# A change to a kernel

A Trainium2 kernel in raw Bass. Each change is traced through the code before it is run; then its result is given, and at the end why.

## The inputs

From the reference program:

~~~python
kernel_name = 'mk_cond_seq_d4_seqx_r4_5c7849'
~~~

The reference program's inputs, by name, type and shape:

~~~text
x: float32 [16, 256, 256]
cond_1024: float32 [16, 256]
mask_BxSxSx11_ik0: int32 [16, 256, 256, 11]
L0_cond_Wm: float32 [256, 1536]
L0_cond_bm: float32 [1536]
L0_cond_Lam_re: float32 [64]
L0_cond_Lam_im: float32 [64]
L0_cond_B_re: float32 [64, 256]
L0_cond_B_im: float32 [64, 256]
L0_cond_C_re: float32 [256, 64]
L0_cond_C_im: float32 [256, 64]
L0_cond_D_diag: float32 [256]
L0_cond_log_step: float32 [64]
L0_cond_Wc: float32 [256, 512]
L0_cond_bc: float32 [512]
L0_cond_W1: float32 [256, 1024]
L0_cond_b1: float32 [1024]
L0_cond_W2: float32 [1024, 256]
L0_cond_b2: float32 [256]
L1_cond_W_self: float32 [256, 512]
L1_cond_b_self: float32 [256]
L1_cond_w_bias: float32 [11]
L1_cond_b_bias: float32 []
L1_cond_Wq: float32 [2, 256, 256]
L1_cond_bq: float32 [2, 256]
L1_cond_Wk: float32 [2, 256, 256]
L1_cond_bk: float32 [2, 256]
L1_cond_Wout: float32 [2, 16, 16, 256]
L1_cond_bout: float32 [2, 256]
L2_cond_ada_w: float32 [256, 1536]
L2_cond_ada_b: float32 [1536]
L2_cond_ssm_w1: float32 [256, 256]
L2_cond_ssm_b1: float32 [256]
L2_cond_ssm_w2: float32 [256, 256]
L2_cond_ssm_b2: float32 [256]
L2_cond_ff_w1: float32 [256, 512]
L2_cond_ff_b1: float32 [512]
L2_cond_ff_w2: float32 [512, 256]
L2_cond_ff_b2: float32 [256]
L3_cond_norm1_w: float32 [256]
L3_cond_film1_w: float32 [256, 512]
L3_cond_film1_b: float32 [512]
L3_cond_q_w: float32 [256, 256]
L3_cond_q_b: float32 [256]
L3_cond_k_w: float32 [256, 256]
L3_cond_k_b: float32 [256]
L3_cond_v_w: float32 [256, 256]
L3_cond_v_b: float32 [256]
L3_cond_proj_w: float32 [256, 256]
L3_cond_proj_b: float32 [256]
L3_cond_norm2_w: float32 [256]
L3_cond_film2_w: float32 [256, 512]
L3_cond_film2_b: float32 [512]
L3_cond_mlp_w1: float32 [256, 1024]
L3_cond_mlp_b1: float32 [1024]
L3_cond_mlp_w2: float32 [1024, 256]
L3_cond_mlp_b2: float32 [256]
~~~

## The kernel

This version passes the check below. Parts that the changes do not touch are left out, as marked.

~~~python
from contextlib import ExitStack
import numpy as np
import concourse.bass as bass
from concourse import mybir
ALU = mybir.AluOpType
# ... lines 6 to 11 stand in the diff
B = 16
NTOK = 256
T = NTOK // P
D = 256
K = D // P
STATES = 64
HEADS, DH, NONGT, LABELS = 16, 16, 20, 11
HPC = 4
# ... lines 20 to 31 left out
MOD = {name: K * n for n, name in enumerate(MOD0 + MOD2 + MOD3)}
NMOD = K * len(MOD)
NMOD0, NMOD2, NMOD3 = K * len(MOD0), K * len(MOD2), K * len(MOD3)
# ... lines 35 to 41 left out
for _name, _n in [("bout0", D), ("bout1", D), ("proj_b", D), ("mlp_b2", D), ("w_bias", LABELS), ("b_bias", 1)]:
    ROWS[_name] = sum(n for _, n in ROWS.values()), _n
NROWS = sum(n for _, n in ROWS.values())
BIASED = ["ff0", "ssm", "ff2"]
GATES = ["s5", "ff0", "ssm", "ff2"]
MLPS = {
    "ff0": (1024, ACT.Gelu_apprx_tanh, "layer", 1e-5),
    "ssm": (256, ACT.Gelu, "layer", 1e-6),
# ... lines 50 to 55 stand in the diff
FIRST, TURNS = 3, 5
LAST = FIRST + 2 * TURNS
def build_program(nc, A, out):
    with ExitStack() as ctx:
        def sb(name, shape, dt=F32):
            return ctx.enter_context(nc.sbuf_tensor(name, shape, dt))
        def sem(name):
            return ctx.enter_context(nc.semaphore(name))
        PS = [ctx.enter_context(nc.psum_tensor(f"bank{i}", [P, 512], F32)) for i in range(8)]
# ... lines 65 to 68 left out
        cols = sb("cols", [P, NCOLS])
        rows = sb("rows", [P, NROWS])
        mod = sb("mod", [P, NMOD, B])
        MS = sb("MS", [P, len(NORMED), K, B])
        MH = sb("MH", [P, len(NORMED), K, B])
        one_ff = sb("one_ff", [P, K, B])
# ... lines 75 to 83 stand in the diff
        cosT = sb("cosT", [P, NTOK])
        sinT = sb("sinT", [P, NTOK])
        decay = sb("decay", [P, NTOK])
# ... lines 87 to 94 stand in the diff
        w_att = sb("w_att", [P, K, 4 * D])
        w_vp = sb("w_vp", [P, K, D])
        att_row = sb("att_row", [P, D])
        bout = sb("bout", [P, D])
        stats = sb("stats", [P, 2, T, 6])
        mv = sb("mv", [P, 2, 6, T])
# ... lines 101 to 103 left out
        xn = sb("xn", [P, 2, T, D])
        hT = sb("hT", [P, 2, K, NTOK])
        gT = sb("gT", [P, 2, 8, NTOK])
        upd = sb("upd", [P, 2, T, D])
        gates = sb("gates", [P, 2, 2, D])
        exT = sb("exT", [P, 2, T, NTOK])
# ... lines 110 to 119 stand in the diff
        zc = gT[:, :, 4, :]
        zs = gT[:, :, 5, :]
# ... lines 122 to 130 stand in the diff
        lab = carve(4 * NONGT)
        cbias = [carve(4 * NONGT).rearrange("p (d t m) -> p d t m", d=2, t=T) for _ in range(2)]
        sfA = carve(K * NTOK).rearrange("p (k n) -> p k n", k=K)
        sfT = [exT[:, i, :, :] for i in range(2)]
        kvrep = carve(K * HPC * NONGT).rearrange("p (k h m) -> p k h m", k=K, h=HPC)
        KB = [carve(4 * HPK * NONGT).rearrange("p (g h m) -> p g h m", g=4, h=HPK) for _ in range(2)]
        VB = [carve(2 * D)[0:HPC * NONGT, :].rearrange("p (d n) -> p d n", d=2) for _ in range(2)]
        sco = [carve(2 * HEADS * NONGT).rearrange("p (g m) -> p g m", m=NONGT) for _ in range(T)]
        prb = [carve(2 * HEADS * NONGT).rearrange("p (g m) -> p g m", m=NONGT) for _ in range(T)]
# ... lines 140 to 146 stand in the diff
        head_mask = sb("head_mask", [P, HPK, NONGT])
        v_mask = sb("v_mask", [HPC * NONGT, HPC, DH])
        qT = gT[:, :, 0:2, :]
        kT = gT[:, :, 2:4, :]
        vp = gT[:, :, 4:6, :]
        ex = gT[:, :, 6:8, :]
        amax = sb("amax", [P, 2, T])
# ... lines 154 to 166 stand in the diff
        act_setup = sem("act_setup")
        silu_ready = sem("silu_ready")
        mod0_psum = sem("mod0_psum")
        mod0_ready = sem("mod0_ready")
        s5_in_ready = sem("s5_in_ready")
        s5_inT_psum = sem("s5_inT_psum")
        s5_ready = sem("s5_ready")
        mod23_psum = sem("mod23_psum")
        gates0_ready = sem("gates0_ready")
        gates2_ready = sem("gates2_ready")
        gates_stored = sem("gates_stored")
        gates2_stored = sem("gates2_stored")
        stored = sem("stored")
        S = {}
        for n in ORDER:
# ... lines 182 to 190 left out
            S[n] = {k: sem(f"{n}_{k}") for k in names}
        gate_loaded = [sem(f"gate_loaded_{i}") for i in range(2)]
        adj_loaded = [sem(f"adj_loaded_{i}") for i in range(2)]
        stats_done, aggr_done, var_ready, rstd_ready, xn_ready = (
            sem(k) for k in ("stats_done", "aggr_done", "var_ready", "rstd_ready", "xn_ready"))
        for n in ("s5", "ff3"):
            S[n]["upd_ready"] = S[n]["out_read"]
        S["att"]["x_ready"] = S["att"]["out_read"]
# ... lines 199 to 208 stand in the diff
        ws_psum = sem("ws_psum")
        ws_ready = sem("ws_ready")
        block = ctx.enter_context(nc.Block())
        def prev(n):
            return S[ORDER[ORDER.index(n) - 1]]
        def wait_x(eng, n, b):
            if n == "s5":
                if isinstance(b, int) and b < 2:
                    eng.wait_ge(L["x0"], 16)
                else:
                    eng.wait_ge(L["x"], 16 * (B // 2 - 1))
            else:
                eng.wait_ge(prev(n)["x_ready"], b + 1)
        def steps(eng, one):
            for b in range(FIRST):
                one(b, b % 2)
            with eng.Fori(0, TURNS) as i:
                for j in range(2):
                    one(i * 2 + (FIRST + j), (FIRST + j) % 2)
            for b in range(LAST, B):
                one(b, b % 2)
        def hid_bank(banks, par, j):
            return j if banks == 4 else banks * par + j
        def loads(b, par):
# ... lines 233 to 242 stand in the diff
                sp.dma_start(dst, src).then_inc(s, 16)
# ... lines 244 to 266 stand in the diff
                        sp.wait_ge(S[n]["x_ready"], b - 1)
# ... lines 268 to 273 stand in the diff
              .then_inc(gates_stored, 16)
            sp.wait_ge(gates_stored, 16)
            load_gate("s5", 0)
            sp.wait_ge(gates2_ready, 1)
            sp.dma_start(gate_dram[:, 4 * D:8 * D], gate_rows[:, 2:4, :, :].rearrange("b g a d -> b (g a d)"))\
              .then_inc(gates2_stored, 16)
            def load_adj(b, par):
                if after(b, 2):
# ... lines 282 to 300 stand in the diff
                if isinstance(b, int):
                    sp.dma_start(ov[:, 2 * b:2 * b + 2, :], X[:, 2 * b:2 * b + 2, :]).then_inc(stored, 16)
                else:
                    sp.dma_start(ov[:, bass.ds(b * 2, 2), :], X[:, bass.ds(b * 2, 2), :]).then_inc(stored, 16)
            steps(sp, store)
            sp.wait_ge(stored, 16 * B)
        @block.gpsimd
        def _(pool):
# ... lines 309 to 317 left out
            pool.affine_select(out=head_mask[:, :, :], in_=head_mask[:, :, :], compare_op=ALU.is_ge, fill=0.0, base=0,
                               pattern=[[-DH, HPK], [0, NONGT]], channel_multiplier=1).then_inc(const_step, 1)
            pool.affine_select(out=v_mask[:, :, :], in_=v_mask[:, :, :], compare_op=ALU.is_ge, fill=0.0, base=0,
                               pattern=[[-NONGT, HPC], [0, DH]], channel_multiplier=1).then_inc(const_step, 1)
# ... lines 322 to 337 left out
            def s5_step(b, par):
                pool.wait_ge(s5["bu_ready"], 2 * (b + 1))
                pool.tensor_tensor(wrot[:, par, :], bu[:, par, 0, :], bu[:, par, 1, :], ALU.add)\
                    .then_inc(s5["rot_ready"], 1)
                pool.wait_ge(s5["scan_ready"], b + 1)
# ... lines 343 to 358 stand in the diff
                        gat_step(b, par)
                steps(pool, one)
                if follow:
                    begin(follow)
                if n in BIASED:
                    add_bias(n, B - 1, (B - 1) % 2)
            def gat_shift(b, t):
                pool.wait_ge(ga["smax_done"], T * b + (t + 1))
                pool.tensor_tensor(sco[t], sco[t], smax[t].unsqueeze(2).broadcast_to([P, 2 * HEADS, NONGT]),
                                   ALU.subtract).then_inc(ga["s_shifted"], 1)
            def gat_weights(b, t):
                pool.wait_ge(ga["srec_done"], T * b + (t + 1))
                pool.tensor_tensor(prb[t], prb[t], srec[t].unsqueeze(2).broadcast_to([P, 2 * HEADS, NONGT]),
                                   ALU.mult).then_inc(ga["w_ready"], 1)
# ... lines 373 to 381 left out
        def _(act):
            act.wait_ge(L["small"], 16 * 5)
            act.activation(sc[:, 0:1], col("log_step"), ACT.Exp).then_inc(act_setup, 1)
            act.wait_ge(setup_step, 1)
            act.activation(sc[:, 2:3], sc[:, 1:2], ACT.Exp).then_inc(act_setup, 1)
            act.activation(sig[:, :, :], cond[:, :, :], ACT.Exp, scale=-1.0).then_inc(silu_ready, 1)
# ... lines 388 to 390 left out
            def modulate(n, b, par):
                s, j = S[n], NORMED.index(n)
                act.wait_ge(s["xT_psum"], b + 1)
                if after(b, 2):
                    act.wait_ge(s5["bu_psum"], b - 1)
                for k in range(K):
# ... lines 397 to 405 stand in the diff
                    act.wait_ge(s["hid_psum"], b * banks + (j + 1))
                    bank = PS[2 + hid_bank(banks, par, j)]
                    for i in range(2):
# ... lines 409 to 414 stand in the diff
                    act.wait_ge(prev("gat")["xT_psum"], B)
                if after(b, 2):
                    act.wait_ge(S["gat"]["xT_psum"], b - 1)
                    act.wait_ge(ga["nz_ready"], b - 1)
                for t in range(T):
                    act.activation(xn[:, par, t, :], X[:, bass.ds(b * 2 + t, 1), :].rearrange("p o d -> p (o d)"),
                                   ACT.Copy, accum_out=rsum[:, par, t:t + 1]).then_inc(ga["xs_ready"], 1)
            def gat_xT(b, par):
                act.wait_ge(S["gat"]["xT_psum"], b + 1)
                if after(b, 2):
                    act.wait_ge(ga["sf_psum"], b - 1)
                act.activation(hT[:, par, :, :].rearrange("p k n -> p (k n)"), PS[0][:, :], ACT.Copy)\
                    .then_inc(S["gat"]["hT_ready"], 1)
            def gat_self(b, par):
# ... lines 429 to 431 left out
                for k in range(K):
                    act.activation(sfA[:, k, :], PS[2][:, k * NTOK:(k + 1) * NTOK], ACT.Identity,
                                   bias=col("b_self", k)).then_inc(ga["sfA_ready"], 1)
            def gat_q(b, par):
                if after(b, 2):
                    act.wait_ge(ga["s_psum"], T * (b - 1))
                for d in range(2):
                    act.wait_ge(ga["q_psum"], 2 * b + (d + 1))
                    for k in range(K):
                        act.activation(QT[par][:, d, k, :], PS[3 - d][:, k * NTOK:(k + 1) * NTOK], ACT.Identity,
                                       bias=col("bq", 2 * d + k)).then_inc(ga["q_ready"], 1)
            def gat_exp(b, par, t):
                act.wait_ge(ga["s_shifted"], T * b + (t + 1))
                if after(b, 1):
                    act.wait_ge(ga["wT_psum"], 4 * b)
                act.activation(prb[t], sco[t], ACT.Exp).then_inc(ga["exp_done"], 1)
            def gat_wT(b, par, t):
                if after(b, 1) and t == 0:
                    act.wait_ge(S["gat"]["out_psum"], b)
                for d in range(2):
                    act.wait_ge(ga["wT_psum"], 4 * b + (2 * t + d + 1))
                    act.activation(wT[0:HPC * NONGT, t, d, :], PS[7 - 7 * d][0:HPC * NONGT, :], ACT.Copy)\
                        .then_inc(ga["wT_ready"], 1)
            def att_qk(b, par):
                for m, (ready, psum, dst, bank, bias) in enumerate(
                        ((at["q_ready"], at["q_psum"], qT, PS[2], "q_b"), (at["k_ready"], at["k_psum"], kT, PS[3], "k_b"))):
                    act.wait_ge(psum, b + 1)
                    if after(b, 2) and m == 0:
                        act.wait_ge(at["s_psum"], b - 1)
                    for k in range(K):
                        act.activation(dst[:, par, k, :], bank[:, k * NTOK:(k + 1) * NTOK], ACT.Identity,
                                       bias=col(bias, k)).then_inc(ready, 1)
            def att_exp(b, par):
                act.wait_ge(at["nmax_done"], b + 1)
                if after(b, 2):
                    act.wait_ge(at["exT_psum"], b - 1)
                    act.wait_ge(at["arec_done"], b - 1)
                for t in range(T):
                    act.activation(ex[:, par, t, :], PS[4][:, t * NTOK:(t + 1) * NTOK], ACT.Exp,
                                   bias=nmax[:, par, t:t + 1], scale=D ** -0.5, accum_out=asum[:, par, t:t + 1])\
                        .then_inc(at["exp_done"], 1)
            def begin(n):
# ... lines 474 to 481 stand in the diff
            def phase(n, follow):
                if n == "gat":
                    gat_xT(1, 1)
                    gat_copy(2, 0)
                    gat_self(0, 0)
                    gat_q(0, 0)
                if n == "att":
                    att_qk(0, 0)
# ... lines 490 to 497 stand in the diff
                        if before_end(b, 2):
                            gat_xT(b + 2, par)
                        gat_exp(b, par, 0)
                        gat_exp(b, par, 1)
                        if before_end(b, 1):
                            gat_q(b + 1, 1 - par)
                        if before_end(b, 3):
# ... lines 505 to 518 left out
        def _(pe):
# ... lines 520 to 531 left out
            pe.wait_ge(L["small"], 16 * 5)
            pe.wait_ge(L["wmod0"], 16)
# ... lines 534 to 540 left out
            def transposes(n, b, par):
                s = S[n]
                if n == "gat":
                    pe.wait_ge(ga["xs_ready"], T * (b + 1))
                    bank = PS[0]
                    if after(b, 1):
                        pe.wait_ge(s["hT_ready"], b)
                    if after(b, 3):
                        pe.wait_ge(ga["wT_ready"], 4 * (b - 2))
                else:
                    pe.wait_ge(xn_ready, T * (nth(n, b) + 1))
                    bank = PS[par]
                    if n == "att" and after(b, 2):
                        pe.wait_ge(at["exT_ready"], b - 1)
                    if prev(n) is S["gat"] and not after(b, 1):
                        pe.wait_ge(ga["wT_ready"], 4 * B)
# ... lines 557 to 560 left out
                tr.then_inc(s["xT_psum"], 1)
            def gat_zero_rows(b, par):
                pe.wait_ge(ga["nz_ready"], b + 1)
# ... lines 564 to 568 left out
                mm.then_inc(ga["nz_psum"], 1)
# ... lines 570 to 575 left out
            def s5_in_mm(b, par):
                s = S["s5"]
                pe.wait_ge(s["hT_ready"], K * (b + 1))
                if after(b, 2):
                    pe.wait_ge(s5["bu_ready"], 2 * (b - 1))
                bank = out_bank("s5", b, par)
# ... lines 582 to 588 left out
            def s5_out_mm(b, par):
                bank = PS[6 + par]
                pe.wait_ge(s5["zc_ready"], b + 1)
                pe.wait_ge(s5["zs_ready"], b + 1)
                for t in range(T):
                    tok = slice(t * P, (t + 1) * P)
                    pe.matmul(bank[:, t * D:(t + 1) * D], zc[:, par, tok], s5_out[:, 0, :], start=False, stop=False,
                              skip_group_check=True)
                    mm = pe.matmul(bank[:, t * D:(t + 1) * D], zs[:, par, tok], s5_out[:, 1, :], start=False,
# ... lines 598 to 624 stand in the diff
                pe.wait_ge(S["gat"]["hT_ready"], b + 1)
                if after(b, 1):
                    pe.wait_ge(ga["q_ready"], 4 * b)
                for m in range(K):
                    group(PS[2][:, m * NTOK:(m + 1) * NTOK],
                          [(w_gat[:, k, m * P:(m + 1) * P], hT[:, par, k, :]) for k in range(K)],
# ... lines 631 to 669 left out
            def gat_wT(b, par, t):
                pe.wait_ge(ga["w_ready"], T * b + (t + 1))
                for d in range(2):
                    bank = PS[7 - 7 * d]
                    if t:
                        pe.wait_ge(ga["wT_ready"], 4 * b + (2 * t + d - 1))
                    elif not d:
                        if after(b, 1):
                            pe.wait_ge(ga["wT_ready"], 4 * b)
                        else:
                            pe.wait_ge(prev("gat")["out_read"], B)
                    elif before_end(b, 2):
                        pe.wait_ge(S["gat"]["hT_ready"], b + 3)
# ... lines 683 to 686 left out
                    tr.then_inc(ga["wT_psum"], 1)
            def gat_out(b, par):
                if after(b, 1):
                    pe.wait_ge(S["gat"]["out_read"], b)
# ... lines 691 to 715 left out
            def att_v(b, par):
                if after(b, 1):
                    pe.wait_ge(at["v_ready"], b)
# ... lines 719 to 724 left out
            def att_scores(b, par):
                pe.wait_ge(at["q_ready"], K * (b + 1))
                pe.wait_ge(at["k_ready"], K * (b + 1))
                if after(b, 1):
                    pe.wait_ge(at["exp_done"], T * b)
# ... lines 730 to 733 left out
            def att_exT(b, par):
                pe.wait_ge(at["exp_done"], T * (b + 1))
# ... lines 736 to 739 left out
                tr.then_inc(at["exT_psum"], 1)
            def att_out(b, par):
                bank = out_bank("att", b, par)
                pe.wait_ge(at["v_ready"], b + 1)
                pe.wait_ge(at["exT_ready"], b + 1)
# ... lines 745 to 748 left out
            def setup23():
                pe.wait_ge(L["wmod23"], 16)
# ... lines 751 to 755 left out
                pe.wait_ge(L["w_gat"], 32)
# ... lines 757 to 765 left out
            def setup_vp():
                pe.wait_ge(L["w_att"], 16)
# ... lines 768 to 771 left out
                           for k in range(K)])
                group(PS[5][:, 0:D], [(col("v_b", k).broadcast_to([P, P]), w_att[:, k, 3 * D:4 * D]) for k in range(K)],
                      ws_psum)
            def begin(n):
                transposes(n, 0, 0)
            def phase(n, follow):
# ... lines 778 to 784 stand in the diff
                    transposes(n, 1, 1)
                    gat_zero_rows(0, 0)
                    gat_self(0, 0)
                    gat_q(0, 0, 0)
                    gat_q(0, 0, 1)
# ... lines 790 to 853 left out
        def _(dve):
# ... lines 855 to 952 left out
            def mods23():
                dve.wait_ge(mod23_psum, 2)
# ... lines 955 to 979 left out
            def statistics(n, b, par):
# ... lines 981 to 988 left out
                dve.tensor_tensor(dif, mean_e, mean_o, ALU.subtract).then_inc(aggr_done, 1)
# ... lines 990 to 1003 left out
            def normalise(n, b, par):
                s, kind = S[n], NORMS[n][0]
                dve.wait_ge(rstd_ready, nth(n, b) + 1)
                if after(b, 2):
                    dve.wait_ge(s["xT_psum"], b - 1)
                for t in range(T):
                    xb = X[:, bass.ds(b * 2 + t, 1), :].rearrange("p o d -> p (o d)")
                    r = rstd[:, par, t:t + 1]
                    if kind == "rms":
                        ins = ts(xn[:, par, t, :], xb, r)
                    else:
                        ins = ts(xn[:, par, t, :], xb, mv[:, par, 0, t:t + 1], r, ALU.subtract, ALU.mult)
                    ins.then_inc(xn_ready, 1)
            def modulate(n, b, par):
                s, j = S[n], NORMED.index(n)
# ... lines 1019 to 1025 stand in the diff
                    ts(hT[:, par, k, :], PS[par][:, k * NTOK:(k + 1) * NTOK], MS[:, j, k, bass.ds(b, 1)],
                       MH[:, j, k, bass.ds(b, 1)], ALU.mult, ALU.add).then_inc(s["hT_ready"], 1)
            def gate(n, b, par):
                s = S[n]
                dve.wait_ge(s["out_psum"], b + 1)
                if n in GATES:
                    dve.wait_ge(gate_loaded[par], loads(b, par) + 8 * B * GATES.index(n))
# ... lines 1033 to 1050 left out
            def s5_scan(b, par):
                dve.wait_ge(s5["rot_ready"], b + 1)
                if after(b, 2):
                    dve.wait_ge(s5["zc_ready"], b - 1)
                    dve.wait_ge(S["s5"]["out_psum"], b - 1)
# ... lines 1056 to 1059 left out
            def gat_nz(b, par):
                dve.wait_ge(ga["xs_ready"], T * (b + 1))
                if after(b, 2):
                    dve.wait_ge(ga["nz_psum"], b - 1)
                ts(nz[:, par, :], rsum[:, par, :], 0.0, None, ALU.not_equal).then_inc(ga["nz_ready"], 1)
            def gat_labels(b, par):
                dve.wait_ge(adj_loaded[par], loads(b, par))
                wb = row("w_bias").unsqueeze(1).broadcast_to([P, 4 * NONGT, LABELS])
                dve.tensor_tensor(adj_w, adj[par], wb, ALU.mult).then_inc(ga["adj_w"], 1)
                dve.tensor_reduce(cnt, adj[par], AX.X, ALU.add).then_inc(ga["adj_used"], 1)
                dve.wait_ge(ga["adj_w"], b + 1)
                dve.tensor_reduce(lab, adj_w, AX.X, ALU.add).then_inc(ga["lab"], 1)
                dve.wait_ge(ga["adj_used"], b + 1)
                ts(pen, cnt, 0.0, NEG, ALU.is_le, ALU.mult).then_inc(ga["pen"], 1)
                dve.wait_ge(ga["lab"], b + 1)
                dve.wait_ge(ga["pen"], b + 1)
                stt(cbias[par].rearrange("p d t m -> p (d t m)"), lab, row("b_bias"), pen, ALU.add, ALU.add)\
                    .then_inc(ga["cb"], 1)
            def gat_sfT(b, par):
                dve.wait_ge(ga["sfA_ready"], K * (b + 1))
                dve.wait_ge(ga["nz_psum"], b + 1)
                if after(b, 2):
                    dve.wait_ge(S["gat"]["out_psum"], b - 1)
# ... lines 1083 to 1098 left out
            def gat_VB(b, par):
# ... lines 1100 to 1102 left out
                M = HPC * NONGT
# ... lines 1104 to 1107 left out
            def gat_bias(b, par, t):
# ... lines 1109 to 1112 left out
                for d in range(2):
                    ins = dve.tensor_tensor(
# ... lines 1115 to 1122 left out
                dve.tensor_reduce(ssum[t], prb[t], AX.X, ALU.add).then_inc(ga["ssum_done"], 1)
                dve.wait_ge(ga["ssum_done"], T * b + (t + 1))
                dve.reciprocal(srec[t], ssum[t]).then_inc(ga["srec_done"], 1)
            def gat_residual(b, par):
                dve.wait_ge(S["gat"]["out_psum"], b + 1)
                o = PS[6][:, :].rearrange("p (t d) -> p t d", t=T)
                dve.tensor_tensor(upd[:, par, :, :], o, bout[:, :].unsqueeze(1).broadcast_to([P, T, D]), ALU.add)\
                   .then_inc(S["gat"]["out_read"], 1)
                dve.wait_ge(S["gat"]["out_read"], b + 1)
                xb = X[:, bass.ds(b * 2, 2), :]
                stt(xb, upd[:, par, :, :], 0.0, xb, ALU.max, ALU.add).then_inc(S["gat"]["x_ready"], 1)
            def att_max(b, par):
                dve.wait_ge(at["s_psum"], b + 1)
                dve.tensor_reduce(amax[:, par, :], PS[4][:, :].rearrange("p (t m) -> p t m", t=T), AX.X, ALU.max)\
                   .then_inc(at["amax_done"], 1)
                dve.wait_ge(at["amax_done"], b + 1)
                if after(b, 2):
                    dve.wait_ge(at["exp_done"], T * (b - 1))
                ts(nmax[:, par, :], amax[:, par, :], -(D ** -0.5)).then_inc(at["nmax_done"], 1)
            def att_v(b, par):
                dve.wait_ge(at["v_psum"], b + 1)
                if after(b, 2):
                    dve.wait_ge(S["att"]["out_psum"], b - 1)
                dve.tensor_copy(vp[:, par, :, :].rearrange("p t d -> p (t d)"), PS[5][:, :]).then_inc(at["v_ready"], 1)
            def att_exT(b, par):
                dve.wait_ge(at["exT_psum"], b + 1)
                if after(b, 2):
                    dve.wait_ge(S["att"]["out_psum"], b - 1)
                dve.tensor_copy(exT[:, par, :, :].rearrange("p m n -> p (m n)"), PS[par][:, :])\
                   .then_inc(at["exT_ready"], 1)
                dve.wait_ge(at["exp_done"], T * (b + 1))
                dve.reciprocal(arec[:, par, :], asum[:, par, :]).then_inc(at["arec_done"], 1)
            def att_residual(b, par):
                xb = X[:, bass.ds(b * 2, 2), :]
                dve.tensor_tensor(xb, xb, att_row[:, :].unsqueeze(1).broadcast_to([P, T, D]), ALU.add)\
                   .then_inc(at["row_added"], 1)
                dve.wait_ge(S["att"]["out_psum"], b + 1)
                dve.wait_ge(at["arec_done"], b + 1)
                dve.wait_ge(at["row_added"], b + 1)
                for t in range(T):
                    xt = X[:, bass.ds(b * 2 + t, 1), :].rearrange("p o d -> p (o d)")
                    ins = stt(xt, PS[6 + par][:, t * D:(t + 1) * D], arec[:, par, t:t + 1], xt, ALU.mult, ALU.add)
                ins.then_inc(S["att"]["out_read"], 1)
# ... lines 1166 to 1175 left out
            def phase(n, follow):
# ... lines 1177 to 1184 left out
                def one(b, par):
                    more = before_end(b, 1)
                    if n in NORMS and before_end(b, 2):
                        statistics(n, b + 2, par)
                    if n in ("s5", *MLPS) and after(b, 2):
                        add_upd(n, b - 2, par)
                    if n == "s5":
# ... lines 1192 to 1197 stand in the diff
                        att_max(b, par)
                        att_exT(b, par)
                        if more:
                            att_v(b + 1, 1 - par)
                    if n in NORMS and before_end(b, 2):
                        normalise(n, b + 2, par)
# ... lines 1204 to 1251 left out
def lay_out(inputs):
    g = {k: np.asarray(v) for k, v in inputs.items()}
    def tiles(w):
        return np.ascontiguousarray(w.reshape(-1, P, w.shape[1]).transpose(1, 0, 2))
# ... lines 1256 to 1260 left out
    a["wmod0"] = tiles(np.concatenate([g["L0_cond_Wm"], g["L0_cond_Wc"]], 1))
    a["wmod23"] = tiles(np.concatenate([g["L2_cond_ada_w"], g["L3_cond_film1_w"], g["L3_cond_film2_w"]], 1))
# ... lines 1263 to 1275 left out
    a["cols"] = np.ascontiguousarray(np.concatenate([parts[n] for n in COLS], 1))
    bout = g["L1_cond_bout"].reshape(2, D)
    a["rows"] = np.concatenate([bout[0], bout[1], g["L3_cond_proj_b"], g["L3_cond_mlp_b2"], g["L1_cond_w_bias"],
                                g["L1_cond_b_bias"].reshape(1)])
    bias = {n: mod_bias[MOD[n] * P:MOD[n] * P + D] for n in ("gate_a", "gate_ff", "gate_msa", "gate_mlp")}
    a["gate_bias"] = np.concatenate(list(bias.values()))
# ... lines 1282 to 1290 stand in the diff
                                       *(w.T for w in wo)], 1))
    a["w_qpart"] = tiles(w_self[D:])
    a["w_att"] = tiles(np.concatenate([g["L3_cond_q_w"], g["L3_cond_k_w"], g["L3_cond_v_w"].T, g["L3_cond_proj_w"]], 1))
    m = g["mask_BxSxSx11_ik0"]
    d0 = m[:, :, :NONGT].reshape(B, T, P, NONGT, LABELS)
    d1 = m[:, :NONGT].transpose(0, 2, 1, 3).reshape(B, T, P, NONGT, LABELS)
    a["adj"] = np.ascontiguousarray(np.stack([d0, d1], 1).transpose(0, 3, 1, 2, 4, 5)).reshape(B, P, -1)
# ... lines 1298 to 1311 left out
~~~

## The check

Each version is built for the chip and then run in the instruction-level simulator with its race detector on. The run must end, and the outputs must be finite and agree with the reference within bounds. A version can fail by a data race, a semaphore race, a deadlock, NaN or inf, wrong values, a read of memory that it has not written, or a refusal by the build. The simulator fills memory that was never written with NaN and refuses most reads of bytes that still belong to an earlier tile. The race detector takes semaphore waits and drains, with what follows from them, as order. Queue order serves between TensorE's matmuls and transposes, except in the row-tile case below; on another engine it does not order a compute instruction's write after an earlier compute instruction's read, whatever the distance. It also counts as data races, when nothing orders them, two engines on one PSUM bank and 32-partition quadrant, reads included; two matmuls from different row tiles of one tiling mode into one bank and quadrant; and two Pool instructions in which different Q7 cores both read or both write the same 16 partitions, the cores being counted from each operand's start partition. A wait on an engine's compute instruction covers its earlier compute instructions. Most reads of SBUF or PSUM bytes last written under another tensor's name are refused, padding included.

## Change 1, to the kernel above

~~~diff
--- before.py
+++ after.py
@@ -6,6 +6,7 @@
 ACT = mybir.ActivationFunctionType
 AX = mybir.AxisListType
 F32 = mybir.dt.float32
+F32R = mybir.dt.float32r
 BF16 = mybir.dt.bfloat16
 I32 = mybir.dt.int32
 P = 128
@@ -50,6 +51,10 @@
     "ff2": (512, ACT.Gelu_apprx_tanh, "layer", 1e-6),
     "ff3": (1024, ACT.Gelu, "rms", 1e-6),
 }
+BANKS = {n: v[0] // P // 2 for n, v in MLPS.items()}
+PIECE = 1024
+WEIGHT_AT = {"ff0": 0, "ssm": 0, "ff2": MLPS["ssm"][0] * 2 * K, "ff3": 0}
+PIECES = {"ff0": 4, "ssm": 7, "ff2": 7, "ff3": 11}
 NORMS = {"s5": ("layer", 1e-5), "att": ("rms", 1e-6), **{n: v[2:] for n, v in MLPS.items()}}
 ORDER = ["s5", "ff0", "gat", "ssm", "ff2", "att", "ff3"]
 NORMED = [n for n in ORDER if n in NORMS]
@@ -75,9 +80,6 @@
         ident = sb("ident", [P, P])
         ident_b = sb("ident_b", [P, P], BF16)
         half_neg = sb("half_neg", [P, T])
-        arena = sb("arena", [P, K * NMOD * P])
-        wmod0 = arena[:, 0:K * NMOD0 * P].rearrange("p (k n) -> p k n", k=K)
-        wmod23 = arena[:, K * NMOD0 * P:].rearrange("p (k n) -> p k n", k=K)
         s5_inT = sb("s5_inT", [P, 2, K, P])
         s5_out = sb("s5_out", [P, 2, D])
         s5_diag = sb("s5_diag", [P, K, P])
@@ -87,8 +89,7 @@
         rot = sb("rot", [P, 2, P])
         sc = sb("sc", [P, 40])
         sign = sb("sign", [P, 1])
-        W1 = {n: sb(f"{n}_w1", [P, K, MLPS[n][0]]) for n in MLPS}
-        W2 = {n: sb(f"{n}_w2", [P, MLPS[n][0] // P, D]) for n in MLPS}
+        w_raw = sb("w_raw", [P, 2, PIECE])
         w_gat = sb("w_gat", [P, K, 7 * D])
         w_qpart = sb("w_qpart", [P, K, D])
         qpart = sb("qpart", [P, K, B])
@@ -110,10 +111,36 @@
         s5_bc = upd[:, :, :, :].rearrange("p a t d -> p (a t) d")
         s5_in = exT[:, 0, :, :]
         s5_tmp = exT[:, 1, :, :]
-        ff3_w1 = W1["ff3"][0:B, :, :].rearrange("b k n -> b (k n)")
-        gate_bias = ff3_w1[:, 0:4 * D].rearrange("b (g d) -> b g d", d=D)
-        out_bias = ff3_w1[:, 4 * D:7 * D].rearrange("b (g d) -> b g d", d=D)
-        gate_rows = W2["ff3"][0:B, :, :].rearrange("b (g a) d -> b g a d", a=2)
+        NW = 2 * K * MLPS["ff0"][0]
+        G_COLS, H_COLS = 2 * 8 * NTOK, 2 * K * NTOK
+        rooms = (nc.sbuf_usable_end - 8 * (NW + G_COLS + H_COLS)) // 64 * 64
+        top = [rooms]
+        def place(name, shape, dt, at):
+            return nc.alloc_sbuf_tensor_at(name, shape, dt, offset=at)
+        def new_room(n):
+            top[0] += 4 * n
+            return top[0] - 4 * n
+        weight_room, split_room, input_room = new_room(2 * NW), new_room(2 * G_COLS), new_room(2 * H_COLS)
+        wmod0 = place("wmod0", [P, K, NMOD0 * P], F32, weight_room)
+        w_hi = place("w_hi", [P, NW], F32R, weight_room)
+        w_lo = place("w_lo", [P, NW], F32R, weight_room + 4 * NW)
+        g_hi = place("g_hi", [P, 2, 8, NTOK], F32R, split_room)
+        g_lo = place("g_lo", [P, 2, 8, NTOK], F32R, split_room + 4 * G_COLS)
+        wmod23 = place("wmod23", [P, K, (NMOD2 + NMOD3) * P], F32, split_room)
+        bias_at = split_room + 4 * K * (NMOD2 + NMOD3) * P
+        gate_bias = place("gate_bias", [B, 4, D], F32, bias_at)
+        out_bias = place("out_bias", [B, 3, D], F32, bias_at + 4 * 4 * D)
+        assert bias_at + 4 * 7 * D <= input_room
+        arena = place("arena", [P, 2 * G_COLS], F32, split_room)
+        h_hi = place("h_hi", [P, 2, K, NTOK], F32R, input_room)
+        h_lo = place("h_lo", [P, 2, K, NTOK], F32R, input_room + 4 * H_COLS)
+        gate_rows = place("gate_rows", [B, 4, 2, D], F32, input_room)
+        def w1(part, n, k, m):
+            a = WEIGHT_AT[n] + k * MLPS[n][0] + m * P
+            return part[:, a:a + P]
+        def w2(part, n, m):
+            a = WEIGHT_AT[n] + K * MLPS[n][0] + m * D
+            return part[:, a:a + D]
         bu = gT[:, :, 0:2, :]
         wrot = gT[:, :, 2, :]
         zst = gT[:, :, 3, :]
@@ -122,9 +149,10 @@
         room = [0]
         def carve(n):
             room[0] += n
-            assert room[0] <= K * NMOD * P
+            assert room[0] <= 2 * G_COLS
             return arena[:, room[0] - n:room[0]]
-        adj = [carve(4 * NONGT * LABELS).bitcast(I32).rearrange("p (g l) -> p g l", l=LABELS) for _ in range(2)]
+        adj = [sb(f"adj{i}", [P, 4 * NONGT, LABELS], I32)[:, :, :] for i in range(2)]
+        rsum = sb("rsum", [P, 2, T])
         adj_w = carve(4 * NONGT * LABELS).rearrange("p (g l) -> p g l", l=LABELS)
         cnt = carve(4 * NONGT)
         pen = carve(4 * NONGT)
@@ -140,7 +168,6 @@
         smax = [carve(2 * HEADS) for _ in range(T)]
         ssum = [carve(2 * HEADS) for _ in range(T)]
         srec = [carve(2 * HEADS) for _ in range(T)]
-        rsum = carve(2 * T).rearrange("p (a t) -> p a t", a=2)
         QT = [gT[:, i, 0:4, :].rearrange("p (d k) n -> p d k n", d=2) for i in range(2)]
         wT = gT[:, :, 4:8, :].rearrange("p a (c2 c) n -> p a c2 (c n)", c2=2)
         nz = sb("nz", [P, 2, T], BF16)
@@ -154,13 +181,17 @@
         nmax = sb("nmax", [P, 2, T])
         asum = sb("asum", [P, 2, T])
         arec = sb("arec", [P, 2, T])
+        assert nc.sbuf_base <= rooms
         gate_dram = nc.dram_tensor("gate_dram", (B, len(GATES) * 2 * D), F32, kind="Internal").ap()
         def col(name, n=0):
             return cols[:, COLS[name][0] + n:COLS[name][0] + n + 1]
         def row(name):
             return rows[:, ROWS[name][0]:ROWS[name][0] + ROWS[name][1]]
         L = {n: sem(f"loaded_{n}") for n in ("small", "x0", "x", "wmod0", "s5", "wmod23", "w_gat", "w_att")}
-        LW = {n: sem(f"loaded_{n}") for n in MLPS}
+        piece_loaded = [sem(f"piece_loaded_{i}") for i in range(2)]
+        w_hi_ready, w_lo_ready = sem("w_hi_ready"), sem("w_lo_ready")
+        h_hi_ready, h_lo_ready, g_hi_ready, g_lo_ready = (
+            sem(k) for k in ("h_hi_ready", "h_lo_ready", "g_hi_ready", "g_lo_ready"))
         consts_done = sem("consts_done")
         const_step = sem("const_step")
         setup_step = sem("setup_step")
@@ -199,10 +230,10 @@
         s5 = {k: sem(f"s5_{k}") for k in
                                 ("bu_psum", "bu_ready", "rot_ready", "scan_ready", "zs_ready", "zc_ready")}
         ga = {k: sem(f"gat_{k}") for k in
-                                ("adj_used", "adj_w", "lab", "cnt", "pen", "cb", "xs_ready", "nz_ready", "nz_psum",
+                                ("adj_used", "adj_w", "lab", "pen", "cb", "xs_ready", "nz_ready", "nz_psum",
                                  "sf_psum", "sfA_ready", "sfT_ready", "kvrep_ready", "q_psum", "q_ready", "k_psum",
                                  "KB_ready", "v_psum", "VB_ready", "s_psum", "s_biased", "smax_done", "s_shifted",
-                                 "exp_done", "ssum_done", "srec_done", "w_ready", "wT_psum", "wT_ready", "bias_done")}
+                                 "exp_done", "ssum_done", "srec_done", "w_ready", "wT_psum", "wT_ready")}
         at = {k: sem(f"att_{k}") for k in
                                 ("q_psum", "q_ready", "k_psum", "k_ready", "v_psum", "v_ready", "s_psum", "amax_done",
                                  "nmax_done", "exp_done", "arec_done", "exT_psum", "exT_ready", "row_added")}
@@ -233,10 +264,26 @@
             return (b - par) * 8 + 16
         def nth(n, b):
             return b + B * NORMED.index(n)
+        def mth(n, b):
+            return b + B * list(MLPS).index(n)
+        def hidden_count(n, b, j=0):
+            earlier = list(MLPS)[:list(MLPS).index(n)]
+            return b * BANKS[n] + (j + B * sum(BANKS[e] for e in earlier))
         def after(b, lag):
             return not isinstance(b, int) or b >= lag
         def before_end(b, ahead):
             return not isinstance(b, int) or b + ahead < B
+        def piece_at(i):
+            return PIECE * (i - max([0] + [c for c in PIECES.values() if c <= i]))
+        def pieces_at(n, b):
+            at = {"s5": {1: [0], 2: [1], LAST: [2], LAST + 1: [3]}, "gat": {0: [4], 1: [5], 2: [6]},
+                  "att": {1: [7], 2: [8], LAST: [9], LAST + 1: [10]}}
+            return at[n][b] if isinstance(b, int) and n in at and b in at[n] else []
+        def hidden_lo(eng, n, b, par):
+            for j in range(BANKS[n]):
+                eng.wait_ge(g_hi_ready, 2 * hidden_count(n, b, j + 1))
+                eng.tensor_tensor(g_lo[:, par, 2 * j:2 * j + 2, :], gT[:, par, 2 * j:2 * j + 2, :],
+                                  g_hi[:, par, 2 * j:2 * j + 2, :], ALU.subtract).then_inc(g_lo_ready, 1)
         @block.sync
         def _(sp):
             def load(dst, src, s):
@@ -244,23 +291,24 @@
             load(cols[:, :], A["cols"], L["small"])
             load(cond[:, :, :], A["cond"], L["small"])
             load(rows[:, :], A["rows"].partition_broadcast(P), L["small"])
-            load(ff3_w1[:, 0:4 * D], A["gate_bias"].partition_broadcast(B), L["small"])
-            load(ff3_w1[:, 4 * D:7 * D], A["out_bias"].partition_broadcast(B), L["small"])
+            load(gate_bias[:, :, :].rearrange("b g d -> b (g d)"), A["gate_bias"].partition_broadcast(B), L["small"])
+            load(out_bias[:, :, :].rearrange("b g d -> b (g d)"), A["out_bias"].partition_broadcast(B), L["small"])
             load(s5_bc[:, :, :], A["s5_bc"], L["s5"])
             xv = A["x"].rearrange("b (t p) d -> p (b t) d", p=P)
             load(X[:, 0:4, :], xv[:, 0:4, :], L["x0"])
-            load(wmod0, A["wmod0"], L["wmod0"])
+            load(wmod0[:, :, :], A["wmod0"], L["wmod0"])
             for c in range(1, B // 2):
                 load(X[:, 4 * c:4 * c + 4, :], xv[:, 4 * c:4 * c + 4, :], L["x"])
-            load(wmod23, A["wmod23"], L["wmod23"])
+            def load_piece(i):
+                if i >= 2:
+                    sp.wait_ge(w_lo_ready, i - 1)
+                load(w_raw[:, i % 2, :], A["w_mlp"][:, i * PIECE:(i + 1) * PIECE], piece_loaded[i % 2])
+            load_piece(0)
+            load_piece(1)
+            load(wmod23[:, :, :], A["wmod23"], L["wmod23"])
             load(w_gat[:, :, :], A["w_gat"], L["w_gat"])
             load(w_qpart[:, :, :], A["w_qpart"], L["w_gat"])
             load(w_att[:, :, :], A["w_att"], L["w_att"])
-            load(W1["ff0"][:, :, :], A["ff0_w1"], LW["ff0"])
-            load(W2["ff0"][:, :, :], A["ff0_w2"], LW["ff0"])
-            for n in ("ssm", "ff2"):
-                load(W1[n][:, :, :], A[f"{n}_w1"], LW[n])
-                load(W2[n][:, :, :], A[f"{n}_w2"], LW[n])
             def load_gate(n, g):
                 def one(b, par):
                     if after(b, 2):
@@ -268,6 +316,9 @@
                     src = gate_dram[bass.ds(b, 1), 2 * D * g:2 * D * (g + 1)]
                     sp.dma_start(gates[:, par, :, :].rearrange("p a d -> p (a d)"),
                                  src.broadcast_to([P, 2 * D])).then_inc(gate_loaded[par], 16)
+                    if n == "s5" and isinstance(b, int) and b == FIRST - 1:
+                        load_piece(2)
+                        load_piece(3)
                 steps(sp, one)
             sp.wait_ge(gates0_ready, 1)
             sp.dma_start(gate_dram[:, 0:4 * D], gate_rows[:, 0:2, :, :].rearrange("b g a d -> b (g a d)"))\
@@ -282,19 +333,26 @@
                     sp.wait_ge(ga["adj_used"], b - 1)
                 src = A["adj"][b] if isinstance(b, int) else A["adj"][bass.ds(b, 1)].rearrange("o p n -> (o p) n")
                 sp.dma_start(adj[par].rearrange("p g l -> p (g l)"), src).then_inc(adj_loaded[par], 16)
-            sp.wait_ge(mod23_psum, 2)
             load_adj(0, 0)
             load_adj(1, 1)
             sp.wait_ge(S["s5"]["x_ready"], B)
+            load_piece(4)
+            load_piece(5)
             load_gate("ff0", 1)
-            steps(sp, lambda b, par: load_adj(b, par) if after(b, 2) else None)
-            sp.wait_ge(gates2_stored, 16)
-            load(W1["ff3"][:, :, :], A["ff3_w1"], LW["ff3"])
-            load(W2["ff3"][:, :, :], A["ff3_w2"], LW["ff3"])
+            def gat_loads(b, par):
+                if after(b, 2):
+                    load_adj(b, par)
+                if isinstance(b, int) and b == FIRST - 1:
+                    load_piece(6)
+            steps(sp, gat_loads)
+            load_piece(7)
+            load_piece(8)
             sp.wait_ge(S["ff0"]["x_ready"], B)
             load_gate("ssm", 2)
             sp.wait_ge(S["ssm"]["x_ready"], B)
             load_gate("ff2", 3)
+            load_piece(9)
+            load_piece(10)
             ov = out.rearrange("b (t p) d -> p (b t) d", p=P)
             def store(b, par):
                 sp.wait_ge(S["ff3"]["x_ready"], b + 1)
@@ -343,16 +401,35 @@
                 if after(b, 2):
                     pool.wait_ge(S["s5"]["out_psum"], b - 1)
                 pool.tensor_tensor(zc[:, par, :], zst[:, par, :], cosT[:, :], ALU.mult).then_inc(s5["zc_ready"], 1)
+            def piece_lo(i):
+                a = piece_at(i)
+                pool.wait_ge(w_hi_ready, i + 1)
+                pool.tensor_tensor(w_lo[:, a:a + PIECE], w_raw[:, i % 2, :], w_hi[:, a:a + PIECE], ALU.subtract)\
+                    .then_inc(w_lo_ready, 1)
+            def input_lo(n, b, par):
+                pool.wait_ge(S[n]["hT_ready"], K * (b + 1))
+                pool.wait_ge(h_hi_ready, mth(n, b) + 1)
+                pool.tensor_tensor(h_lo[:, par, :, :], hT[:, par, :, :], h_hi[:, par, :, :], ALU.subtract)\
+                    .then_inc(h_lo_ready, 1)
             def begin(n):
                 if n in NORMS:
                     inv_std(n, 0, 0)
                     inv_std(n, 1, 1)
+                if n in MLPS:
+                    input_lo(n, 0, 0)
             def phase(n, follow):
                 def one(b, par):
                     if n in NORMS and before_end(b, 2):
                         inv_std(n, b + 2, par)
                     if n == "s5":
                         s5_step(b, par)
+                    if n in MLPS:
+                        if n != "ff2":
+                            hidden_lo(pool, n, b, par)
+                        if before_end(b, 1):
+                            input_lo(n, b + 1, 1 - par)
+                    for i in pieces_at(n, b):
+                        piece_lo(i)
                     if n in BIASED and after(b, 1):
                         add_bias(n, b - 1, 1 - par)
                     if n == "gat":
@@ -397,9 +474,27 @@
                     act.activation(hT[:, par, k, :], PS[par][:, k * NTOK:(k + 1) * NTOK], ACT.Identity,
                                    bias=MH[:, j, k, bass.ds(b, 1)], scale=MS[:, j, k, bass.ds(b, 1)])\
                         .then_inc(s["hT_ready"], 1)
+            def input_hi(n, b, par):
+                j = NORMED.index(n)
+                act.wait_ge(S[n]["xT_psum"], b + 1)
+                if n == "ff0" and not after(b, 2):
+                    act.wait_ge(gates2_stored, 16)
+                if after(b, 2):
+                    act.wait_ge(S[n]["hid_psum"], (b - 1) * BANKS[n])
+                for k in range(K):
+                    ins = act.activation(h_hi[:, par, k, :], PS[par][:, k * NTOK:(k + 1) * NTOK], ACT.Identity,
+                                         bias=MH[:, j, k, bass.ds(b, 1)], scale=MS[:, j, k, bass.ds(b, 1)])
+                ins.then_inc(h_hi_ready, 1)
+            def piece_hi(i):
+                a = piece_at(i)
+                act.wait_ge(piece_loaded[i % 2], 16 * (i // 2 + 1))
+                for n, follow in (("ff0", "ssm"), ("ff2", "ff3")):
+                    if PIECES[n] <= i < PIECES[follow]:
+                        act.wait_ge(S[n]["out_psum"], B)
+                act.activation(w_hi[:, a:a + PIECE], w_raw[:, i % 2, :], ACT.Copy).then_inc(w_hi_ready, 1)
             def hidden(n, b, par):
                 s, (H, fn, _, _) = S[n], MLPS[n]
-                banks = H // P // 2
+                banks = BANKS[n]
                 if after(b, 2):
                     act.wait_ge(s["out_psum"], b - 1)
                 for j in range(banks):
@@ -409,6 +504,8 @@
                         m = 2 * j + i
                         act.activation(gT[:, par, m, :], bank[:, i * NTOK:(i + 1) * NTOK], fn,
                                        bias=col(f"{n}_b1", m)).then_inc(s["hid_ready"], 1)
+                        act.activation(g_hi[:, par, m, :], bank[:, i * NTOK:(i + 1) * NTOK], fn,
+                                       bias=col(f"{n}_b1", m)).then_inc(g_hi_ready, 1)
             def gat_copy(b, par):
                 wait_x(act, "gat", b)
                 if not after(b, 2):
@@ -474,8 +571,9 @@
                 if n == "s5":
                     act.wait_ge(mod0_ready, 1)
                     modulate(n, 0, 0)
+                if n in MLPS:
+                    input_hi(n, 0, 0)
                 if n == "gat":
-                    act.wait_ge(mod23_psum, 2)
                     gat_copy(0, 0)
                     gat_copy(1, 1)
                     gat_xT(0, 0)
@@ -490,8 +588,12 @@
                 def one(b, par):
                     if n == "s5" and before_end(b, 1):
                         modulate(n, b + 1, 1 - par)
+                    for i in pieces_at(n, b):
+                        piece_hi(i)
                     if n in MLPS:
                         hidden(n, b, par)
+                        if before_end(b, 1):
+                            input_hi(n, b + 1, 1 - par)
                     if n == "gat":
                         if before_end(b, 1):
                             gat_self(b + 1, 1 - par)
@@ -598,27 +700,28 @@
                                    stop=True, skip_group_check=True)
                 mm.then_inc(S["s5"]["out_psum"], 1)
             def up(n, b, par):
-                s, H = S[n], MLPS[n][0]
-                banks = H // P // 2
-                pe.wait_ge(s["hT_ready"], K * (b + 1))
+                s, banks = S[n], BANKS[n]
+                pe.wait_ge(h_lo_ready, mth(n, b) + 1)
                 for j in range(banks):
                     if banks == 4 and after(b, 1):
-                        pe.wait_ge(s["hid_ready"], (b - 1) * 2 * banks + 2 * (j + 1))
+                        pe.wait_ge(g_hi_ready, 2 * hidden_count(n, b - 1, j + 1))
                     if banks < 4 and after(b, 2) and j == 0:
-                        pe.wait_ge(s["hid_ready"], (b - 1) * 2 * banks)
+                        pe.wait_ge(g_hi_ready, 2 * hidden_count(n, b - 1))
                     for i in range(2):
                         m = 2 * j + i
                         group(PS[2 + hid_bank(banks, par, j)][:, i * NTOK:(i + 1) * NTOK],
-                              [(W1[n][:, k, m * P:(m + 1) * P], hT[:, par, k, :]) for k in range(K)],
+                              [(w1(w, n, k, m), h[:, par, k, :]) for k in range(K)
+                               for w, h in ((w_lo, h_hi), (w_hi, h_hi), (w_hi, h_lo))],
                               s["hid_psum"] if i else None)
             def down(n, b, par):
                 s, H = S[n], MLPS[n][0]
                 M = H // P
                 bank = out_bank(n, b, par)
-                pe.wait_ge(s["hid_ready"], M * (b + 1))
+                pe.wait_ge(g_lo_ready, hidden_count(n, b + 1))
                 for t in range(T):
                     group(bank[:, t * D:(t + 1) * D],
-                          [(gT[:, par, m, t * P:(t + 1) * P], W2[n][:, m, :]) for m in range(M)],
+                          [(g[:, par, m, t * P:(t + 1) * P], w2(w, n, m)) for m in range(M)
+                           for g, w in ((g_lo, w_hi), (g_hi, w_hi), (g_hi, w_lo))],
                           s["out_psum"] if t == T - 1 else None)
             WG = {name: slice(i * D, (i + 1) * D) for i, name in enumerate(("self", "q0", "q1", "k0", "k1"))}
             def gat_self(b, par):
@@ -778,7 +881,7 @@
                 if n == "s5":
                     pe.wait_ge(s5_ready, 1)
                 if n in MLPS:
-                    pe.wait_ge(LW[n], 32)
+                    pe.wait_ge(w_lo_ready, PIECES[n])
                 if n == "ff0":
                     pe.wait_ge(ws_ready, 2)
                 if n == "gat":
@@ -1019,7 +1122,7 @@
                 dve.wait_ge(s["xT_psum"], b + 1)
                 if after(b, 2):
                     if n in MLPS:
-                        dve.wait_ge(s["hid_psum"], (b - 1) * (MLPS[n][0] // P // 2))
+                        dve.wait_ge(s["hid_psum"], (b - 1) * BANKS[n])
                     else:
                         dve.wait_ge(at["v_psum"], b - 1)
                 for k in range(K):
@@ -1192,6 +1295,8 @@
                         s5_rotate(b, par)
                     if n in MLPS and more:
                         modulate(n, b + 1, 1 - par)
+                    if n == "ff2":
+                        hidden_lo(dve, n, b, par)
                     if n == "att":
                         if more:
                             modulate(n, b + 1, 1 - par)
@@ -1282,9 +1387,9 @@
     a["out_bias"] = np.concatenate([g["L0_cond_b2"], g["L2_cond_ssm_b2"], g["L2_cond_ff_b2"]])
     br, bi, cr, ci = g["L0_cond_B_re"], g["L0_cond_B_im"], g["L0_cond_C_re"].T, g["L0_cond_C_im"].T
     a["s5_bc"] = np.ascontiguousarray(np.stack([np.concatenate(v) for v in ((br, bi), (bi, br), (cr, ci), (ci, cr))], 1))
-    for n, w1, w2 in (("ff0", "L0_cond_W1", "L0_cond_W2"), ("ssm", "L2_cond_ssm_w1", "L2_cond_ssm_w2"),
-                      ("ff2", "L2_cond_ff_w1", "L2_cond_ff_w2"), ("ff3", "L3_cond_mlp_w1", "L3_cond_mlp_w2")):
-        a[f"{n}_w1"], a[f"{n}_w2"] = tiles(g[w1]), tiles(g[w2])
+    a["w_mlp"] = np.concatenate([tiles(g[n]).reshape(P, -1) for n in (
+        "L0_cond_W1", "L0_cond_W2", "L2_cond_ssm_w1", "L2_cond_ssm_w2", "L2_cond_ff_w1", "L2_cond_ff_w2",
+        "L3_cond_mlp_w1", "L3_cond_mlp_w2")], 1)
     w_self = g["L1_cond_W_self"].T
     wo = g["L1_cond_Wout"].reshape(2, D, D)
     a["w_gat"] = tiles(np.concatenate([w_self[:D], *(w.T for w in g["L1_cond_Wq"]), *(w.T for w in g["L1_cond_Wk"]),
~~~

### Trace

1. The diff, hunk by hunk.
- `F32R`, `BANKS` (ff0 4, ssm 1, ff2 2, ff3 4), `PIECE` 1024, `WEIGHT_AT` (ff2 1024, others 0), cumulative `PIECES` 4, 7, 7, 11.
- `arena`, `W1`, `W2` go; `w_raw` [P, 2, 1024] comes.
- Three hand-placed rooms: weight (`wmod0`, `w_hi`, `w_lo`), split (`g_hi`, `g_lo`, `wmod23`, `gate_bias`, `out_bias`, `arena`), input (`h_hi`, `h_lo`, `gate_rows`).
- `adj`, `rsum` get tensors of their own; assert on `nc.sbuf_base`.
- `LW` gives way to `piece_loaded` and six hi/lo semaphores; `cnt`, `bias_done` go.
- Helpers `mth`, `hidden_count`, `piece_at`, `pieces_at`, `hidden_lo`.
- SP: eleven `load_piece` calls; the `mod23_psum` and `gates2_stored` waits go.
- Pool: `piece_lo`, `input_lo`, `hidden_lo`.
- ACT: `input_hi`, `piece_hi`, a second activation into `g_hi`; its `mod23_psum` wait goes.
- PE: `up`, `down` use three float32r products and new waits, same banks.
- DVE: `hidden_lo` for ff2. Host: `w_mlp`.

2. Sizes. NW = 4096, G_COLS = 4096, H_COLS = 1024; rooms take 8·9216 = 73728 bytes. `w_mlp` has 4096+1024+2048+4096 = 11264 columns, 11 pieces. `piece_at`: 0–3 give 0..3072; 4, 5, 6 give 0, 1024, 2048; 7–10 give 0..3072. ff2 `w2` ends at 1024+1024+4·256 = 3072, in range. `gate_rows` is 8192 bytes, the input room. `MOD0..3`, `HPK` and several `sb` tensors are left out, so the asserts cannot be summed. Semaphores: four plus two go, eight come.

3. Operands. Does any engine write or read float32r illegally? ACT writes it, Pool and DVE read it beside fp32 and write it, PE reads both operands as it. DMAs land only in F32 and I32 tensors, so the casting restriction on a float32r destination is avoided. On engine writes of this dtype the Trainium skill does not say. If the hi write rounds, hi+lo loses only the lo·lo term. The point stays open as a build risk.

4. Pieces through `w_raw`. `load_piece(i)` waits `w_lo_ready ≥ i-1`: `piece_lo(i-2)` is done, and it waited `w_hi_ready`, so both readers of the slot have finished. `piece_hi(10)` waits `piece_loaded[0] ≥ 96`, the sixth even load; each slot has one DMA in flight. `piece_hi` 4–6 wait ff0 `out_psum ≥ 16`, 7–10 wait ff2 `out_psum ≥ 16`, covering all earlier PE reads; `piece_lo` follows through `w_hi_ready`. `pieces_at` uses b = 0, 1, 2, 13, 14, all Python integers since FIRST = 3 and LAST = 13.

5. Can the SP queue close a cycle?
- Pieces 2, 3 follow s5 gate 2 and need `piece_lo(0)`, `piece_lo(1)` at Pool's s5 b = 1, 2. `s5_step(2)` needs `scan_ready ≥ 3`; DVE before that needs gates up to 2 at most, already issued.
- Pieces 4, 5 need `w_lo_ready ≥ 3, 4`, reached at s5 b = 13, 14.
- Piece 6 follows `load_adj(2)` and needs `piece_lo(4)` at Pool's gat b = 0, after `piece_hi(4)` in ACT's `one(0)`, which needs labels for b ≤ 2 at most. `piece_hi(6)` at b = 2 then has its load.
- Piece 8 needs `piece_lo(6)`, gat b = 2.
- Pieces 9, 10 follow the ff2 gates and need att b = 1, 2; no gate load comes later. The stores start after.
No cycle appears, though DVE's gat order is left out.

6. Removed waits on `mod23_psum`. SP's guarded `adj` and ACT's guarded `rsum`; both are now outside the shared room. SP still reads `gate_dram[:, 4D:6D]` for ssm without `gates2_stored`. ACT's `input_hi("ff0", 0)` waits `gates2_stored ≥ 16`, then `h_hi_ready`, `h_lo_ready`, PE, ff0 `x_ready`, and SP waits `S["ff0"]["x_ready"] ≥ B` before `load_gate("ssm", 2)`. That chain orders it.

7. First writes into aliased rooms.
- `h_hi` over `gate_rows`: the same `gates2_stored` wait; `gates_stored` was waited by SP before that DMA. `h_lo` waits `h_hi_ready`.
- `w_hi` over `wmod0`: `piece_hi(0)` comes after `modulate` waited s5 `xT_psum`, a PE instruction issued in `begin`, after the `wmod0` setup at line 533.
- `g_hi`/`g_lo` over `wmod23` and the biases: `hidden("ff0", 0)` follows `gates2_stored`, hence `gates2_ready`; `mods23` begins with `mod23_psum ≥ 2`, and `hid_psum` comes from PE after `ws_ready ≥ 2`. The bias reads in `mods23` are left out.
- `arena` over `g_hi`/`g_lo` in gat: DVE's `gat_labels` waits only `adj_loaded`, and `adj[0]` is loaded early. Where DVE first calls it is left out. If it ran before DVE's wait on ff0 `out_psum ≥ 15`, `adj_w` would clobber `g_hi[:, 0]` and race. The printed ACT writer `sfA` comes after ff0's end through PE, as do `prb` and Pool's `sco`.
- `g_hi` over `arena` in ssm: ACT waits `hid_psum`, after `h_lo_ready`, after DVE's `hT_ready` for ssm. Whether all arena readers precede that depends on where PE calls `up(ssm, 0)`, not printed; its `w_lo_ready ≥ 7` wait sits in `phase`, after gat.

8. PSUM. `PS[par]` is now read by DVE `modulate` and ACT `input_hi`, both after `xT_psum`: two engines on one bank? DVE runs `modulate(n, b+1, 1-par)` early in `one(b)` after `xT_psum ≥ b+2` and `hid_psum ≥ b·BANKS`. ACT runs `input_hi(n, b+1, 1-par)` after `hidden(n, b)`, waiting `xT_psum ≥ b+2` and `hid_psum`. Take ff0 b = 0, the two `begin` calls: ACT waits `xT_psum ≥ 1` and `gates2_stored`; DVE `modulate(ff0, 0, 0)` waits `xT_psum ≥ 1` only. Both read `PS[0][:, 0:512]`. `input_hi` never waits `hT_ready`; DVE's `modulate` never waits `h_hi_ready`.

9. Is there an indirect order? ACT before DVE would need DVE to know `h_hi_ready ≥ 1`, which only Pool waits on, and Pool's `input_lo` also needs `hT_ready ≥ 2`, so it is downstream of both reads. DVE before ACT would need `gates2_ready` to come after `modulate(ff0, 0)`. DVE's `begin` is left out, but a middle trip settles it. For batch 5, ACT knows `xT_psum ≥ 6` and, from `hidden(4)`, `hid_psum ≥ 20`, that is `up(4)`, which implies `h_lo_ready ≥ 5` and `hT_ready ≥ 10`: DVE `modulate(4)` only. `xT_psum ≥ 6` implies `normalise(5)`, issued in DVE's `one(3)`, while `modulate(5)` is in `one(4)`. `out_psum ≥ 3` reaches back further still. DVE `modulate(5)` knows `hid_psum ≥ 16`, hence `input_hi(3)`, and from `gate` at most `down(4)`, hence ACT's `hidden(4)`, which precedes `input_hi(5)`. Neither read of `PS[1]` is ordered after the other. The Trainium skill, "PSUM — Partial Sum Buffer", states that ScalarE and VectorE reads of one bank and quadrant collide, and the check counts the pair as a data race.

10. Remaining counts. `down(ff0, 0)` waits `g_lo_ready ≥ 4`; `down(ssm, 0)` waits 65; ff3's last waits 64+16+32+64 = 176, the total. `hidden_lo` waits `g_hi_ready`, raised after the `gT` write on ACT. `up` waits `g_hi_ready ≥ 2(j+1)` at b = 1 before reusing bank 2+j. These agree.

11. Weighing. The unordered ACT and DVE reads of `PS[par]` in every MLP phase hold on every schedule and are met first in ff0. A build refusal over float32r or space would come earlier but is not shown by the printed lines. The forecast is a data race on the PSUM bank.

Verdict before the run: it fails with a data race (chance of passing: 7 in 100).

### Result

The version failed with a data race.

~~~text
PsumBankConflict: PSUM bank conflict (core 0): DVE READ(bank0) and the earlier Activation READ(bank0) both use PSUM bank 0, partitions 0-31, and nothing orders them: the earlier instruction is Activation instruction #43 and engine DVE is only synchronized with Activation instructions through #41.
Prior Instruction I-1243 : ACT Activation out=[dt.float32r@h_hi_58_set+256:[[1024, 128], [1, 256]]] in=[dt.float32@bank0_set+256:[[512, 128], [1, 256]], dt.float32@MH_set+48:[[192, 128], [1, 1]], dt.float32@MS_set+48:[[192, 128], [1, 1]], 0] func=ActivationFunctionType.Identity  update:S[h_hi_ready]++1
Current Instruction I-7324 : DVE TensorScalarPtr wait:S[ff0_xT_psum]>=1 out=[dt.float32@hT_set:[[1024, 128], [1, 256]]] in=[dt.float32@bank0_set:[[512, 128], [1, 256]], dt.float32@MS_set+32:[[192, 128], [1, 1]], dt.float32@MH_set+32:[[192, 128], [1, 1]]] op0=AluOpType.mult reverse0=False op1=AluOpType.add reverse1=False apply_transpose=False is_tensor_scalar_addr=False is_scalar_tensor_tensor=False is_tensor_tensor_scan=False negate_second_output=False  update:S[ff0_hT_ready]++1
~~~

## Trying a fix

Steps 8 and 9 found it. Activation #43, I-1243, is the `k` = 1 read in `input_hi("ff0", 0, 0)`; I-7324 is DVE's `k` = 0 read in `modulate`, waiting only for `ff0_xT_psum` ≥ 1. DVE knows Activation through #41. `input_hi` has to wait for both DVE reads.

~~~diff
--- before.py
+++ after.py
@@ -478,4 +478,5 @@
                 j = NORMED.index(n)
                 act.wait_ge(S[n]["xT_psum"], b + 1)
+                act.wait_ge(S[n]["hT_ready"], K * (b + 1))
                 if n == "ff0" and not after(b, 2):
                     act.wait_ge(gates2_stored, 16)
~~~

Each DVE `modulate` raises `hT_ready` K times, so K * (b + 1) covers both its reads. The following `hidden` already needs `hT_ready` through `h_lo_ready` and `up`, so no cycle should arise. The next transpose into the same bank must still follow ACT's read; that rests on PE likely issuing `up(b)` before `transposes(b + 2)`. Unprinted gat order and float32r handling may hide a second fault. Passing is more likely than not. Chance of passing: 69 in 100.

The patched version passed the check.

The pass confirms that `hT_ready` at `K * (b + 1)` orders ACT's reads after DVE's and closes no cycle; the patched version was not run on a chip. It cures the fault. The forecast's order of `up(b)` before `transposes(b + 2)` was a marked guess at left-out lines. Pool's own `hT_ready` wait in `input_lo` is now redundant, as `h_hi_ready` follows it.

## Why change 1 failed

The check counts two engines on one bank and quadrant as a race when nothing orders them, reads included and disjoint columns too. The Trainium skill, "PSUM — Partial Sum Buffer", agrees: such a pair raises `PSUM_COLLISION` and readers mostly get wrong data, so a chip is harmed whenever the reads overlap (not run). DVE's read stands in the passing kernel, where no printed ACT instruction read the transposed input in an MLP phase.

The trace in hindsight. Step 8 named the reported pair, and step 9 excluded an indirect order; both hold. The counts in steps 4, 5 and 10 recount correctly against the printed code.

Step 9's placement of DVE's `gate` and step 7's arena and bias orderings rested on left-out lines. The result settles step 3's build risk over float32r and step 2's unsummed asserts: the build accepted the kernel. The patched version keeps the `arena` aliasing unchanged, so the simulator found no race there; that settles nothing about the chip.

To carry over. When a change adds a second engine that reads a PSUM tile another engine already evacuates, check that one access is ordered after the other, by a wait on its semaphore or through a chain of waits. A shared wait on the producer orders neither reader, even for disjoint columns of one bank and quadrant.
